# A change to a kernel

A Trainium2 kernel in Tile for eight cores. Each change is traced through the code before it is run; then its result is given, and at the end why.

## The inputs

From the reference program:

~~~python
kernel_name = 'mk_seq_preln_d1_jaxref_r4_6e9f82'
~~~

The reference program's inputs, by name, type and shape, before any split over the cores:

~~~text
L0_attn_u: bfloat16 [4, 2048, 256]
L0_attn_W_in: bfloat16 [1024, 256]
L0_attn_b_in: bfloat16 [1024]
L0_attn_W_x: bfloat16 [48, 512]
L0_attn_b_x: bfloat16 [48]
L0_attn_W_dt: bfloat16 [512, 16]
L0_attn_b_dt: bfloat16 [512]
L0_attn_A_log: bfloat16 [512, 16]
L0_attn_D: bfloat16 [512]
L0_attn_W_out: bfloat16 [256, 512]
L0_attn_b_out: bfloat16 [256]
L0_ffn_Wg: bfloat16 [4, 256]
L0_ffn_bg: bfloat16 [4]
L0_ffn_Wi: bfloat16 [1024, 256]
L0_ffn_Wo: bfloat16 [256, 1024]
L0_ffn_A: bfloat16 [4, 4, 256]
L0_ffn_B: bfloat16 [4, 1024, 4]
~~~

## The kernel

This version passes the check below.

~~~python
import concourse.bass as bass
import concourse.tile as tile
from concourse import mybir
F32 = mybir.dt.float32
BF = mybir.dt.bfloat16
U32 = mybir.dt.uint32
ALU = mybir.AluOpType
ACT = mybir.ActivationFunctionType
ENG = mybir.EngineType
ALL8 = [list(range(8))]
T = 2048
SIZES = [256, 512, 512, 512, 256]
STARTS = [sum(SIZES[:i]) for i in range(len(SIZES))]
NCH = len(SIZES)
MAXC = 512
RECV_BASE = [64, 0, 64, 0, 96]
RECV_TILE = [1, 0, 0, 1, 1]
def input_shard_spec():
    return {
        "L0_attn_W_dt": ("hbm", None),
        "L0_attn_b_dt": ("hbm",),
        "L0_attn_A_log": ("hbm", None),
        "L0_attn_D": ("hbm",),
        "L0_attn_W_out": (None, "hbm"),
    }
def kernel(tc, ins, outs):
    nc = tc.nc
    out = outs[0]
    u = ins["L0_attn_u"]
    W_in = ins["L0_attn_W_in"]
    b_in = ins["L0_attn_b_in"]
    pid = nc.sync.snap(nc.sync.partition_id())
    bat = nc.sync.snap(pid // 2)
    half = nc.sync.snap(pid % 2)
    from contextlib import ExitStack
    with ExitStack() as es:
        C = es.enter_context(tc.tile_pool(name="const", bufs=1))
        W = es.enter_context(tc.tile_pool(name="work", bufs=2))
        P = es.enter_context(tc.tile_pool(name="psum", bufs=1, space=bass.MemoryType.PSUM))
        DR = es.enter_context(tc.tile_pool(name="dram", bufs=1, space=bass.MemoryType.DRAM))
        def misc(dtype=F32):
            n = 512 if dtype == F32 else 1024
            return P.tile([128, n], dtype, name="misc", tag="misc", bufs=3)
        u_sb = C.tile([128, 16, 256], BF, name="u_sb")
        win_x = W.tile([128, 4, 256], BF, name="win_x", tag="psend", bufs=1)
        wx_nat = C.tile([48, 512], BF, name="wx_nat")
        winh = C.tile([128, 2, 2, 256], BF, name="winh")
        wdt_nat = C.tile([128, 2, 16], BF, name="wdt_nat")
        binx_b = C.tile([128, 4], BF, name="binx_b")
        binh_b = C.tile([128, 2, 2], BF, name="binh_b")
        bx_row = C.tile([1, 3, 32], BF, name="bx_row")
        vec_b = C.tile([128, 2, 2], BF, name="vec_b")
        alog_b = C.tile([128, 2, 16], BF, name="alog_b")
        wout_nat = C.tile([128, 2, 256], BF, name="wout_nat")
        ident = C.tile([128, 128], BF, name="ident")
        ones1 = C.tile([1, 128], BF, name="ones1")
        mhalf = C.tile([128, 16], F32, name="mhalf")
        iota16 = C.tile([128, 4, 4], F32, name="iota16")
        wi_nat = W.tile([128, 8, 256], BF, name="wi_nat", tag="hs", bufs=2)
        wo_nat = W.tile([128, 2, 1024], BF, name="wo_nat", tag="hs", bufs=2)
        bm_nat = C.tile([128, 8, 4, 4], BF, name="bm_nat")
        ag_nat = C.tile([128, 256], BF, name="ag_nat")
        bg_row = C.tile([1, 24], BF, name="bg_row")
        bo_row = C.tile([1, 256], BF, name="bo_row")
        ures = C.tile([128, 8, 256], BF, name="ures")
        unT = C.tile([128, 2, T], BF, name="unT")
        dt = C.tile([128, 2, T], F32, name="dt")
        sz = C.tile([128, 2, T], BF, name="sz")
        A_sb = C.tile([128, 2, 16], F32, name="A_sb")
        vec = C.tile([128, 2, 2], F32, name="vec")
        binh = C.tile([128, 2, 2], F32, name="binh")
        bdbc = C.tile([96, 1], F32, name="bdbc")
        dD = C.tile([128, 2, 128], BF, name="dD")
        mv = C.tile([128, 16, 2], F32, name="mv")
        rstd = C.tile([128, 16], F32, name="rstd")
        wxT = C.tile([128, 4, 96], BF, name="wxT")
        wf = C.tile([128, 2, 96], BF, name="wf")
        winT = C.tile([128, 2, 2, 2, 128], BF, name="winT")
        wdtT = C.tile([16, 2, 128], BF, name="wdtT")
        woutT = C.tile([128, 2, 256], BF, name="woutT")
        wiT = C.tile([128, 8, 2, 128], BF, name="wiT")
        woT = C.tile([128, 8, 256], BF, name="woT")
        bmT = C.tile([128, 1024], BF, name="bmT")
        agT = C.tile([128, 2, 24], BF, name="agT")
        laT = C.tile([128, 2, 256], BF, name="laT")
        la = [C.tile([128, 2, 128], BF, name=f"la{i}") for i in range(2)]
        cdram = [DR.tile([16, SIZES[c]], BF, name=f"cdram{c}") for c in range(NCH)]
        recvt = [C.tile([128, 8, 256], BF, name=f"recvt{i}") for i in range(2)]
        recv = [recvt[RECV_TILE[c]][RECV_BASE[c]:RECV_BASE[c] + SIZES[c] // 8] for c in range(NCH)]
        every = [nc.dram_tensor(f"every{c}", [SIZES[c] // 256, 8, 8, 16, 256], BF) for c in range(NCH)]
        cc = es.enter_context(tc.collective(
            replica_groups=ALL8, sems=2 * NCH,
            shared_outs=[r[:] for r in recvt] + [e[:, :, :, :, :] for e in every]))
        sems = cc.sems
        ub = u[bass.ds(bat, 1), :, :].rearrange("o (j p) k -> p (o j) k", p=128)
        def blocks(c):
            return range(STARTS[c] // 128, (STARTS[c] + SIZES[c]) // 128)
        def cols(c):
            return slice(STARTS[c], STARTS[c] + SIZES[c])
        def load_u(c):
            b = blocks(c)
            nc.sync.dma_start(out=u_sb[:, b.start:b.stop, :], in_=ub[:, b.start:b.stop, :])
        def load_ures(c):
            j0 = STARTS[c] // 256
            nt = SIZES[c] // 128
            m = 16 * nt
            src = u[:, cols(c), :].rearrange("b (t r i) k -> r b t i k", r=8, i=16)
            for b in range(4):
                j, v = divmod(b * m, 128)
                nc.sync.dma_start(out=ures[v:v + m, j0 + j, :],
                                  in_=src[bass.ds(pid, 1), b].rearrange("o t i k -> (o t) i k"))
        xs = {}
        dtxT = {}
        dtx = {}
        Bt = {}
        dbc = {}
        Cb = {}
        Dg = {}
        def ln_stats(c, bl):
            sts = []
            for j in bl:
                sts.append(W.tile([128, 6], F32, name="st", bufs=4))
                nc.vector.bn_stats(out=sts[-1][:], in_=u_sb[:, j, :])
            for st, j in zip(sts, bl):
                nc.vector.bn_aggr(out=mv[:, j, :], in_=st[:])
            ve = W.tile([128, 4], F32, name="ve", bufs=2)
            n = len(bl)
            nc.vector.tensor_scalar(out=ve[:, 0:n], in0=mv[:, bl.start:bl.stop, 1], scalar1=1e-5, scalar2=None,
                                    op0=ALU.add)
            nc.gpsimd.tensor_tensor(out=rstd[:, bl.start:bl.stop], in0=ve[:, 0:n], in1=mhalf[:, 0:n], op=ALU.pow)
        nbias = C.tile([128, 16], F32, name="nbias")
        uns = {}
        def ln_norm(c, bl):
            b0 = blocks(c).start
            if bl.start == b0:
                uns[c] = W.tile([128, 4, 256], BF, name="un", bufs=1)
            nc.vector.scalar_tensor_tensor(out=nbias[:, bl.start:bl.stop], in0=mv[:, bl.start:bl.stop, 0], scalar=-1.0,
                                           in1=rstd[:, bl.start:bl.stop], op0=ALU.mult, op1=ALU.mult)
            for j in bl:
                if c == 0:
                    nc.vector.tensor_scalar(out=uns[c][:, j - b0, :], in0=u_sb[:, j, :], scalar1=rstd[:, j:j + 1],
                                            scalar2=nbias[:, j:j + 1], op0=ALU.mult, op1=ALU.add)
                else:
                    nc.scalar.activation(uns[c][:, j - b0, :], u_sb[:, j, :], ACT.Identity, scale=rstd[:, j:j + 1],
                                         bias=nbias[:, j:j + 1])
        def ln_T(c):
            n = len(blocks(c))
            un = uns[c]
            ps = misc(BF)
            v = ps[:, 0:n * 256].rearrange("p (b t) -> p b t", b=2)
            for i in range(n):
                for kb in range(2):
                    nc.tensor.transpose(v[:, kb, i * 128:(i + 1) * 128], un[:, i, kb * 128:(kb + 1) * 128], ident[:])
            nc.scalar.copy(out=unT[:, :, cols(c)], in_=v)
        def do_dbc(c):
            n = SIZES[c]
            ps = misc()
            for kb in range(2):
                nc.tensor.matmul(ps[0:96, 0:n], lhsT=wf[:, kb, :], rhs=unT[:, kb, cols(c)],
                                 start=kb == 0, stop=kb == 1)
            d = W.tile([96, MAXC], BF, name="dbc", bufs=4)
            dbc[c] = d
            nc.scalar.activation(d[:, 0:n], ps[0:96, 0:n], ACT.Identity, bias=bdbc[:])
            nc.sync.dma_start(out=cdram[c][:], in_=d[64:80, 0:n])
        def do_bt(c):
            nb = SIZES[c] // 128
            ps = misc(BF)
            v = ps[:, 0:nb * 16].rearrange("p (b n) -> p b n", b=nb)
            for j in range(nb):
                nc.tensor.transpose(v[:, j, :], dbc[c][32:48, j * 128:(j + 1) * 128], ident[32:48, 32:48])
            t_ = W.tile([128, 4, 16], BF, name="Bt", bufs=2)
            Bt[c] = t_
            nc.vector.tensor_copy(out=t_[:, 0:nb], in_=v)
        def softplus(c, q):
            n = SIZES[c]
            ps = misc()
            nc.tensor.matmul(ps[:, 0:n], lhsT=wdtT[:, q, :], rhs=dbc[c][0:16, 0:n], start=True, stop=True)
            nc.scalar.activation(dt[:, q, cols(c)], ps[:, 0:n], ACT.Softplus, bias=vec[:, 0, q:q + 1])
        def silu(c, q):
            n = SIZES[c]
            ps = misc()
            for kb in range(2):
                nc.tensor.matmul(ps[:, 0:n], lhsT=winT[:, 1, q, kb, :], rhs=unT[:, kb, cols(c)],
                                 start=kb == 0, stop=kb == 1)
            nc.scalar.activation(sz[:, q, cols(c)], ps[:, 0:n], ACT.Silu, bias=binh[:, 1, q:q + 1])
        def do_x(c, q):
            n = SIZES[c]
            if q == 0:
                xs[c] = W.tile([128, 2, MAXC], BF, name="xs", bufs=2)
            ps = misc()
            for kb in range(2):
                nc.tensor.matmul(ps[:, 0:n], lhsT=winT[:, 0, q, kb, :], rhs=unT[:, kb, cols(c)],
                                 start=kb == 0, stop=kb == 1)
            nc.scalar.activation(xs[c][:, q, 0:n], ps[:, 0:n], ACT.Identity, bias=binh[:, 0, q:q + 1])
        def do_dtx(c, q):
            n = SIZES[c]
            nb = n // 128
            if q == 0:
                dtx[c] = W.tile([128, 2, MAXC], BF, name="dtx", bufs=1)
                dtxT[c] = W.tile([128, 2, 4, 128], BF, name="dtxT", bufs=2)
            nc.vector.tensor_tensor(out=dtx[c][:, q, 0:n], in0=dt[:, q, cols(c)], in1=xs[c][:, q, 0:n], op=ALU.mult)
            ps = misc(BF)
            v = ps[:, 0:n].rearrange("p (b t) -> p b t", b=nb)
            for j in range(nb):
                nc.tensor.transpose(v[:, j, :], dtx[c][:, q, j * 128:(j + 1) * 128], ident[:])
            nc.scalar.copy(out=dtxT[c][:, q, 0:nb], in_=v)
        def do_cb(c, g):
            n = SIZES[c]
            t_ = W.tile([128, 4, MAXC], BF, name="Cb", bufs=3)
            Cb[c, g] = t_
            src = cdram[c][4 * g:4 * g + 4, :].unsqueeze(0).to_broadcast([128, 4, n])
            nc.sync.dma_start(out=t_[:, :, 0:n], in_=src)
        def do_diag(c, g):
            nb = SIZES[c] // 128
            d = W.tile([128, 4, 4, 128], BF, name="Dg", bufs=3)
            Dg[c, g] = d
            nc.gpsimd.affine_select(
                out=d[:, 0:nb], in_=Bt[c][:, 0:nb, 4 * g:4 * g + 4].unsqueeze(3).to_broadcast([128, nb, 4, 128]),
                pattern=[[0, nb], [0, 4], [1, 128]], base=0, channel_multiplier=-1,
                compare_op=ALU.is_equal, fill=0.0)
        def weights2(a):
            ps5 = misc(BF)
            v = ps5[:, 0:512].rearrange("p (q b m) -> p q b m", q=2, b=2)
            for q in range(2):
                for kb in range(2):
                    nc.tensor.transpose(v[:, q, kb, :], winh[:, a, q, kb * 128:(kb + 1) * 128], ident[:])
            nc.scalar.copy(out=winT[:, a], in_=v)
        def weights3():
            ps = misc(BF)
            v = ps[:, 0:512].rearrange("p (q b m) -> p q b m", q=2, b=2)
            for o in range(2):
                for q in range(2):
                    nc.tensor.transpose(v[:, q, o, :], wout_nat[:, o, q * 128:(q + 1) * 128], ident[:])
            nc.scalar.copy(out=woutT[:].rearrange("p q (o m) -> p q o m", o=2), in_=v)
        def weights4():
            for h in range(2):
                ps = misc(BF)
                v = ps[:].rearrange("p (f b m) -> p f b m", f=4, b=2)
                for f in range(4):
                    for kb in range(2):
                        nc.tensor.transpose(v[:, f, kb, :], wi_nat[:, 4 * h + f, kb * 128:(kb + 1) * 128], ident[:])
                nc.scalar.copy(out=wiT[:, 4 * h:4 * h + 4], in_=v)
                yield
            for h in range(2):
                ps = misc(BF)
                v = ps[:].rearrange("p (f o m) -> p f o m", f=4, o=2)
                for f in range(4):
                    for o in range(2):
                        fb = 4 * h + f
                        nc.tensor.transpose(v[:, f, o, :], wo_nat[:, o, fb * 128:(fb + 1) * 128], ident[:])
                nc.scalar.copy(out=woT[:, 4 * h:4 * h + 4].rearrange("p f (o m) -> p f o m", o=2), in_=v)
                yield
            ps = misc(BF)
            for f in range(8):
                nc.tensor.transpose(ps[0:16, f * 128:(f + 1) * 128],
                                    bm_nat[:, f].rearrange("p e r -> p (e r)"), ident[:])
            nc.scalar.copy(out=bmT[0:16, :], in_=ps[0:16, :])
            nc.sync.dma_start(out=bmT[64:80, :], in_=bmT[0:16, :])
            nc.sync.dma_start(out=bmT[96:112, :], in_=bmT[0:16, :])
            yield
            ps = misc(BF)
            v = ps[:, 0:256].rearrange("p (b m) -> p b m", b=2)
            for kb in range(2):
                nc.tensor.transpose(v[:, kb, :], ag_nat[:, kb * 128:(kb + 1) * 128], ident[:])
            nc.scalar.copy(out=agT[:], in_=v[:, :, 0:24])
            yield
        yz = {}
        def outproj(c):
            nt = SIZES[c] // 128
            ps_send = W.tile([128, 4, 256], BF, name="psend", tag="psend", bufs=1)
            for t2 in range(nt // 2):
                ps = misc()
                for k in range(2):
                    t = 2 * t2 + k
                    for q in range(2):
                        nc.tensor.matmul(ps[:, k * 256:(k + 1) * 256], lhsT=yz[c][:, q, t * 128:(t + 1) * 128],
                                         rhs=woutT[:, q, :], start=q == 0, stop=q == 1)
                nc.scalar.copy(out=ps_send[:, 2 * t2:2 * t2 + 2, :], in_=ps[:].rearrange("p (k d) -> p k d", k=2))
                yield
            inc = cc.remote_dma_broadcast_einops(recv[c], ps_send[:, 0:nt, :], remote_sem=sems[2 * c],
                                                 rearrange="R (S p) t d -> S (t p) R d", sizes={"p": 16})
            cc.wait_inc(sems[2 * c], inc, acquire=[recv[c]])
            yield
        def ffn(c):
            J = SIZES[c] // 256
            N = J * 128
            m = SIZES[c] // 8
            b0 = RECV_BASE[c]
            rv = recvt[RECV_TILE[c]]
            j0 = STARTS[c] // 256
            vb = 4 // J
            def residual(px):
                nc.tensor.matmul(px[:, 0:J * 256], lhsT=ident[:],
                                 rhs=ures[:, j0:j0 + J].rearrange("p j k -> p (j k)"),
                                 start=True, stop=False, skip_group_check=True)
                for j in range(J):
                    nc.tensor.matmul(px[:, j * 256:(j + 1) * 256], lhsT=ones1[:], rhs=bo_row[:], start=False,
                                     stop=False, skip_group_check=True)
                for j in range(J):
                    for bp in range(vb):
                        o = px[m * bp:m * bp + m, j * 256:(j + 1) * 256]
                        for r in range(2):
                            nc.tensor.matmul(o, lhsT=ident[b0:b0 + m, b0:b0 + m],
                                             rhs=rv[b0:b0 + m, 2 * (vb * j + bp) + r, :],
                                             start=False, stop=r == 1, skip_group_check=True,
                                             **({} if J == 2 else {"tile_position": (b0, m * bp)}))
            px = misc()
            residual(px)
            x1 = W.tile([128, 2, 256], F32, name="x1", bufs=2)
            nc.scalar.copy(out=x1[:, 0:J].rearrange("p j k -> p (j k)"), in_=px[:, 0:J * 256])
            yield
            mv2 = W.tile([128, 2, 2], F32, name="mv2", bufs=2)
            sts = []
            for j in range(J):
                sts.append(W.tile([128, 6], F32, name="st", bufs=4))
                nc.vector.bn_stats(out=sts[-1][:], in_=x1[:, j, :])
            for j in range(J):
                nc.vector.bn_aggr(out=mv2[:, j, :], in_=sts[j][:])
            ve = W.tile([128, 2], F32, name="ve2", bufs=2)
            nc.vector.tensor_scalar(out=ve[:, 0:J], in0=mv2[:, 0:J, 1], scalar1=1e-5, scalar2=None, op0=ALU.add)
            rs = W.tile([128, 2], F32, name="rs2", bufs=2)
            nc.gpsimd.tensor_tensor(out=rs[:, 0:J], in0=ve[:, 0:J], in1=mhalf[:, 0:J], op=ALU.pow)
            yield
            xn = W.tile([128, 2, 256], BF, name="xn", bufs=1)
            nb2 = W.tile([128, 2], F32, name="nb2", bufs=2)
            nc.vector.scalar_tensor_tensor(out=nb2[:, 0:J], in0=mv2[:, 0:J, 0], scalar=-1.0, in1=rs[:, 0:J],
                                           op0=ALU.mult, op1=ALU.mult)
            for j in range(J):
                if c == NCH - 1:
                    nc.vector.tensor_scalar(out=xn[:, j, :], in0=x1[:, j, :], scalar1=rs[:, j:j + 1],
                                            scalar2=nb2[:, j:j + 1], op0=ALU.mult, op1=ALU.add)
                else:
                    nc.scalar.activation(xn[:, j, :], x1[:, j, :], ACT.Identity, scale=rs[:, j:j + 1],
                                         bias=nb2[:, j:j + 1])
            ps = misc(BF)
            v = ps[:, 0:2 * N].rearrange("p (b t) -> p b t", b=2)
            for j in range(J):
                for kb in range(2):
                    nc.tensor.transpose(v[:, kb, j * 128:(j + 1) * 128], xn[:, j, kb * 128:(kb + 1) * 128], ident[:])
            xnT = W.tile([128, 2, 256], BF, name="xnT", bufs=2)
            nc.scalar.copy(out=xnT[:, :, 0:N], in_=v)
            yield
            pg = misc()
            g = pg[:, 0:64].rearrange("p (j m) -> p j m", j=2)
            for j in range(J):
                for kb in range(2):
                    nc.tensor.matmul(g[:, j, 0:24], lhsT=xnT[:, kb, j * 128:(j + 1) * 128], rhs=agT[:, kb, :],
                                     start=kb == 0, stop=False)
                nc.tensor.matmul(g[:, j, 0:24], lhsT=ones1[:], rhs=bg_row[:], start=False, stop=True)
            yield
            lg = W.tile([128, 2, 24], F32, name="lg", bufs=2)
            nc.vector.tensor_copy(out=lg[:, 0:J], in_=g[:, 0:J, 0:24])
            m8 = W.tile([128, 2, 8], F32, name="m8", bufs=2)
            ix = W.tile([128, 2, 8], U32, name="ix", bufs=2)
            ixf = W.tile([128, 2, 8], F32, name="ixf", bufs=2)
            for j in range(J):
                nc.vector.max(out=m8[:, j, :], in_=lg[:, j, 16:24])
            for j in range(J):
                nc.vector.max_index(out=ix[:, j, :], in_max=m8[:, j, :], in_values=lg[:, j, 16:24])
            nm = W.tile([128, 2], F32, name="nm", bufs=2)
            nc.vector.tensor_scalar(out=nm[:, 0:J], in0=m8[:, 0:J, 0], scalar1=-1.0, scalar2=None, op0=ALU.mult)
            nc.vector.tensor_copy(out=ixf[:, 0:J], in_=ix[:, 0:J])
            lab = la[c % 2]
            for j in range(J):
                for s in range(2):
                    nc.vector.scalar_tensor_tensor(
                        out=lab[:, j, 64 * s:64 * s + 16], in0=iota16[:].rearrange("p e r -> p (e r)"),
                        scalar=ixf[:, j, s:s + 1], in1=lg[:, j, 0:16], op0=ALU.is_equal, op1=ALU.mult)
            nc.vector.tensor_scalar(out=lab[:, 0:J, 96:112], in0=lab[:, 0:J, 0:16], scalar1=-1.0, scalar2=None,
                                    op0=ALU.mult)
            pl = misc(BF)
            for j in range(J):
                nc.tensor.transpose(pl[:, j * 128:(j + 1) * 128], lab[:, j, :], ident[:])
            nc.scalar.copy(out=laT[0:64, 0, 0:N], in_=pl[0:64, 0:N])
            nc.scalar.copy(out=laT[64:128, 1, 0:N], in_=pl[64:128, 0:N])
            e8 = W.tile([128, 2, 4], F32, name="e8", bufs=2)
            ss = W.tile([128, 2], F32, name="ss", bufs=2)
            for j in range(J):
                nc.scalar.activation(e8[:, j, :], m8[:, j, 0:4], ACT.Exp, bias=nm[:, j:j + 1],
                                     accum_out=ss[:, j:j + 1])
            yield
            wa = W.tile([128, 2], F32, name="wa", bufs=2)
            wb = W.tile([128, 2], F32, name="wb", bufs=2)
            hs = [None, None]
            nf = 4 // J
            def ffn1():
                kf = 4 // J
                for s in range(2):
                    hs[s] = W.tile([128, 8, 256], BF, name="hs", tag="hs", bufs=2)
                ph = {}
                def second(i):
                    for k in range(kf):
                        f = kf * i + k
                        nc.tensor.matmul(ph[i][:, k * N:(k + 1) * N], lhsT=bmT[:, f * 128:(f + 1) * 128],
                                         rhs=laT[:, 1, 0:N], start=False, stop=True, skip_group_check=True)
                    relu(1, i)
                def relu(s, i):
                    nc.scalar.activation(hs[s][:, kf * i:kf * i + kf, 0:N],
                                         ph[i][:, 0:512].rearrange("p (k t) -> p k t", k=kf), ACT.Relu)
                for i in range(8 // kf + 1):
                    if i:
                        second(i - 1)
                    if i < 8 // kf:
                        ph[i] = misc()
                        for k in range(kf):
                            f = kf * i + k
                            o = ph[i][:, k * N:(k + 1) * N]
                            for kb in range(2):
                                nc.tensor.matmul(o, lhsT=wiT[:, f, kb, :], rhs=xnT[:, kb, 0:N],
                                                 start=k == 0 and kb == 0, stop=False, skip_group_check=True)
                            nc.tensor.matmul(o, lhsT=bmT[:, f * 128:(f + 1) * 128],
                                             rhs=laT[:, 0, 0:N], start=False, stop=True, skip_group_check=True)
                        relu(0, i)
                    yield
            po = [None, None]
            def ffn2(s):
                po[s] = misc()
                for j in range(J):
                    for f in range(8):
                        nc.tensor.matmul(po[s][:, j * 256:(j + 1) * 256], lhsT=hs[s][:, f, j * 128:(j + 1) * 128],
                                         rhs=woT[:, f, :], start=f == 0, stop=f == 7)
                    yield
            o_sb = W.tile([128, 2, 256], BF, name="o_sb", bufs=1)
            tw = [None, None]
            def addw(s):
                w_ = wa if s == 0 else wb
                if c == NCH - 1:
                    dst = x1 if s == 0 else o_sb
                    for j in range(J):
                        nc.vector.scalar_tensor_tensor(out=dst[:, j, :], in0=po[s][:, j * 256:(j + 1) * 256],
                                                       scalar=w_[:, j:j + 1], in1=x1[:, j, :], op0=ALU.mult,
                                                       op1=ALU.add)
                    return
                tw[s] = W.tile([128, 2, 256], BF, name="tw", bufs=2)
                for j in range(J):
                    nc.scalar.activation(tw[s][:, j, :], po[s][:, j * 256:(j + 1) * 256], ACT.Copy,
                                         scale=w_[:, j:j + 1])
            g1 = ffn1()
            next(g1)
            nc.vector.reciprocal(out=wa[:, 0:J], in_=ss[:, 0:J])
            nc.vector.tensor_tensor(out=wb[:, 0:J], in0=e8[:, 0:J, 1], in1=wa[:, 0:J], op=ALU.mult)
            yield
            yield from g1
            yield from ffn2(0)
            addw(0)
            yield from ffn2(1)
            addw(1)
            if c < NCH - 1:
                pf = misc()
                residual(pf)
                for s in range(2):
                    nc.tensor.matmul(pf[:, 0:J * 256], lhsT=ident[:], rhs=tw[s][:, 0:J].rearrange("p j k -> p (j k)"),
                                     start=False, stop=s == 1, skip_group_check=True)
                nc.scalar.copy(out=o_sb[:, 0:J].rearrange("p j k -> p (j k)"), in_=pf[:, 0:J * 256])
                yield
            inc = 0
            for j in range(J):
                inc += cc.remote_dma_broadcast_einops(every[c][j], o_sb[:, j, :], remote_sem=sems[2 * c + 1],
                                                      repeat="R (a p) k -> S a R p k", sizes={"p": 16})
            cc.wait_inc(sems[2 * c + 1], inc, acquire=[every[c][:, :, :, :, :]])
            yield
            if c < NCH - 1:
                yield from idle(4)
            nc.sync.dma_start(out=out[:, cols(c), :],
                              in_=every[c][:, :, :, :, :].rearrange("j (v t) r i k -> (j v) (t r i) k", v=4 // J))
            yield
        pairs = [(c, g, n2, q) for c in range(NCH) for g in range(4) for n2 in range(2) for q in range(2)]
        NP = len(pairs)
        at = {}
        pbt = {}
        ht = {}
        hct = {}
        yps = {}
        def st_E(s):
            if not 0 <= s < NP:
                return
            c, g, n2, q = pairs[s]
            for k in range(2):
                n = 4 * g + 2 * n2 + k
                a = W.tile([128, MAXC], F32, name="a", bufs=8)
                at[s, k] = a
                nc.scalar.activation(a[:, 0:SIZES[c]], dt[:, q, cols(c)], ACT.Exp, scale=A_sb[:, q, n:n + 1])
        def st_B(s, k):
            if not 0 <= s < NP:
                return
            c, g, n2, q = pairs[s]
            pb = P.tile([128, MAXC], F32, name="pb", bufs=3)
            pbt[s, k] = pb
            for j in range(SIZES[c] // 128):
                nc.tensor.matmul(pb[:, j * 128:(j + 1) * 128], lhsT=dtxT[c][:, q, j, :],
                                 rhs=Dg[c, g][:, j, 2 * n2 + k, :], start=True, stop=True)
        def st_S(s, k):
            if not 0 <= s < NP:
                return
            c, g, n2, q = pairs[s]
            n = SIZES[c]
            if k == 0:
                ht[s] = W.tile([128, 2, MAXC], BF, name="h", bufs=18)
            init = 0.0 if c == 0 else ht[s - 16][:, k, SIZES[c - 1] - 1:SIZES[c - 1]]
            nc.vector.tensor_tensor_scan(out=ht[s][:, k, 0:n], data0=at.pop((s, k))[:, 0:n],
                                         data1=pbt.pop((s, k))[:, 0:n], initial=init, op0=ALU.mult, op1=ALU.add)
        def st_M(s, eng):
            c, g, n2, q = pairs[s]
            n = SIZES[c]
            hc = W.tile([128, 2, MAXC], BF, name="hc", bufs=5)
            hct[s] = hc
            eng.tensor_tensor(out=hc[:, :, 0:n], in0=ht[s][:, :, 0:n], in1=Cb[c, g][:, 2 * n2:2 * n2 + 2, 0:n],
                              op=ALU.mult)
        def st_Y(s):
            if not 0 <= s < NP:
                return
            c, g, n2, q = pairs[s]
            n = SIZES[c]
            hc = hct.pop(s)
            if (g, n2) == (0, 0):
                yps[c, q] = P.tile([128, MAXC], F32, name=f"y{q}", bufs=1)
                nc.tensor.matmul(yps[c, q][:, 0:n], lhsT=dD[:, q, :], rhs=xs[c][:, q, 0:n], start=True, stop=False)
            last = (g, n2) == (3, 1)
            for k in range(2):
                nc.tensor.matmul(yps[c, q][:, 0:n], lhsT=ident[:], rhs=hc[:, k, 0:n], start=False, stop=last and k == 1)
        def st_Z(s):
            if not 0 <= s < NP:
                return
            c, g, n2, q = pairs[s]
            if (g, n2) == (3, 1):
                n = SIZES[c]
                if q == 0:
                    yz[c] = W.tile([128, 2, MAXC], BF, name="yz", bufs=1)
                nc.vector.tensor_tensor(out=yz[c][:, q, 0:n], in0=yps[c, q][:, 0:n], in1=sz[:, q, cols(c)],
                                        op=ALU.mult)
                if q == 1:
                    A.append(outproj(c))
                    A.append(idle(4))
                    A.append(ffn(c))
        def idle(n):
            for _ in range(n):
                yield
        def step(qu):
            while qu:
                try:
                    next(qu[0])
                    return True
                except StopIteration:
                    qu.pop(0)
            return False
        def seq(*fs):
            for f in fs:
                f()
                yield
        def prep_ln(c):
            bl = blocks(c)
            for i in range(0, len(bl), 2):
                ln_stats(c, bl[i:i + 2])
                yield
            for i in range(0, len(bl), 2):
                ln_norm(c, bl[i:i + 2])
                if i + 2 < len(bl):
                    yield
            ln_T(c)
            yield
            do_dbc(c)
            yield
        def prep_x(c):
            do_x(c, 0)
            do_bt(c)
            yield
            do_x(c, 1)
            yield
        def prep_dtx(c):
            for q in range(2):
                do_dtx(c, q)
                yield
        def act_batch(sp, sl):
            for c in sp:
                for q in range(2):
                    softplus(c, q)
            for c in sl:
                for q in range(2):
                    silu(c, q)
            yield
        A = []
        B = []
        def late_loads():
            ld = nc.sync.dma_start
            yield load_u(2)
            yield ld(out=wout_nat[:], in_=ins["L0_attn_W_out"][:, :].rearrange("(o p) k -> p o k", p=128))
            yield load_u(3)
            yield load_u(4)
            yield ld(out=wi_nat[:], in_=ins["L0_ffn_Wi"][:, :].rearrange("(f p) k -> p f k", p=128))
            yield ld(out=wo_nat[:], in_=ins["L0_ffn_Wo"][:, :].rearrange("(o p) f -> p o f", p=128))
            for e in range(4):
                yield ld(out=bm_nat[:, :, e, :], in_=ins["L0_ffn_B"][e].rearrange("(f p) r -> p f r", p=128))
            yield ld(out=ag_nat[0:16, :], in_=ins["L0_ffn_A"][:, :, :].rearrange("e r d -> (e r) d"))
            yield ld(out=ag_nat[16:20, :], in_=ins["L0_ffn_Wg"][:, :])
            yield ld(out=bg_row[:, 16:20], in_=ins["L0_ffn_bg"][:].rearrange("(o e) -> o e", o=1))
            yield ld(out=bo_row[:], in_=ins["L0_attn_b_out"][:].rearrange("(o e) -> o e", o=1))
            for c in range(NCH):
                yield load_ures(c)
        with tc.manual_schedule():
            nc.scalar.dma_start(out=wx_nat[:], in_=ins["L0_attn_W_x"][:, :])
            load_u(0)
            nc.scalar.dma_start(out=win_x[:], in_=W_in[0:512, :].rearrange("(i p) k -> p i k", p=128))
            wv = W_in[:, :].rearrange("(a h q p) k -> h p a q k", a=2, h=2, q=2)
            bv = b_in[:].rearrange("(a h q p) -> h p a q", a=2, h=2, q=2)
            def load_winh(a):
                nc.sync.dma_start(out=winh[:, a], in_=wv[bass.ds(half, 1), :, a].rearrange("o p q k -> (o p) q k"))
            def load_binh(a):
                nc.sync.dma_start(out=binh_b[:, a], in_=bv[bass.ds(half, 1), :, a].rearrange("o p q -> (o p) q"))
            load_winh(0)
            nc.vector.memset(bx_row[:], 0.0)
            nc.scalar.dma_start(out=alog_b[:], in_=ins["L0_attn_A_log"][:, :].rearrange("(q p) r -> p q r", p=128))
            nc.scalar.dma_start(out=binx_b[:], in_=b_in[0:512].rearrange("(i p) -> p i", p=128))
            nc.scalar.dma_start(out=bx_row[:, :, 0:16],
                                in_=ins["L0_attn_b_x"][:].rearrange("(o i m) -> o i m", o=1, i=3))
            nc.sync.dma_start(out=wdt_nat[:], in_=ins["L0_attn_W_dt"][:, :].rearrange("(q p) r -> p q r", p=128))
            nc.scalar.dma_start(out=vec_b[:, 0, :], in_=ins["L0_attn_b_dt"][:].rearrange("(q p) -> p q", p=128))
            nc.scalar.dma_start(out=vec_b[:, 1, :], in_=ins["L0_attn_D"][:].rearrange("(q p) -> p q", p=128))
            load_binh(0)
            load_u(1)
            load_winh(1)
            load_binh(1)
            nc.gpsimd.memset(ident[:], 1.0)
            nc.gpsimd.affine_select(out=ident[:], in_=ident[:], pattern=[[1, 128]], base=0, channel_multiplier=-1,
                                    compare_op=ALU.is_equal, fill=0.0)
            nc.gpsimd.memset(mhalf[:], -0.5)
            nc.vector.memset(wxT[:], 0.0)
            nc.vector.memset(ones1[:], 1.0)
            nc.scalar.preload_act_table(ACT.Exp)
            ps = misc(BF)
            v = ps[:, 0:192].rearrange("p (i m) -> p i m", i=4)
            for i in range(4):
                nc.tensor.transpose(v[:, i, :], wx_nat[:, i * 128:(i + 1) * 128], ident[0:48, 0:48])
            nc.vector.tensor_copy(out=wxT[:].rearrange("p i (s m) -> p i s m", s=3)[:, :, :, 0:16],
                                  in_=v.rearrange("p i (s m) -> p i s m", s=3))
            ps2 = misc()
            for kb in range(2):
                for i in range(4):
                    nc.tensor.matmul(ps2[:, kb * 96:(kb + 1) * 96], lhsT=win_x[:, i, kb * 128:(kb + 1) * 128],
                                     rhs=wxT[:, i, :], start=i == 0, stop=i == 3)
            nc.vector.tensor_copy(out=wf[:], in_=ps2[:, 0:192].rearrange("p (b m) -> p b m", b=2))
            ln_stats(0, blocks(0))
            weights2(0)
            nc.scalar.activation(A_sb[:].rearrange("p q n -> p (q n)"), alog_b[:].rearrange("p q n -> p (q n)"), ACT.Exp)
            nc.scalar.preload_act_table(ACT.Softplus)
            ps3 = misc()
            for i in range(4):
                nc.tensor.matmul(ps3[0:96, 0:1], lhsT=wxT[:, i, :], rhs=binx_b[:, i:i + 1], start=i == 0, stop=False)
            nc.tensor.matmul(ps3[0:96, 0:1], lhsT=bx_row[:].rearrange("p i m -> p (i m)"), rhs=ones1[:, 0:1],
                             start=False, stop=True)
            nc.vector.tensor_copy(out=bdbc[:], in_=ps3[0:96, 0:1])
            ps4 = misc(BF)
            v = ps4[0:16, 0:256].rearrange("p (q m) -> p q m", q=2)
            for q in range(2):
                nc.tensor.transpose(v[:, q, :], wdt_nat[:, q, :], ident[:])
            nc.vector.tensor_copy(out=wdtT[:], in_=v)
            ln_norm(0, blocks(0))
            ln_T(0)
            nc.vector.tensor_scalar(out=A_sb[:], in0=A_sb[:], scalar1=-1.0, scalar2=None, op0=ALU.mult)
            nc.vector.tensor_copy(out=vec[:], in_=vec_b[:])
            nc.vector.tensor_copy(out=binh[:, 0], in_=binh_b[:, 0])
            do_dbc(0)
            softplus(0, 0)
            softplus(0, 1)
            do_bt(0)
            do_diag(0, 0)
            do_cb(0, 0)
            do_x(0, 0)
            do_x(0, 1)
            do_dtx(0, 0)
            do_dtx(0, 1)
            do_cb(0, 1)
            for q in range(2):
                nc.gpsimd.tensor_scalar(out=dD[:, q, :], in0=ident[:], scalar1=vec[:, 1, q:q + 1], scalar2=None,
                                        op0=ALU.mult)
            nc.gpsimd.iota(iota16[:], pattern=[[1, 4], [0, 4]], base=0, channel_multiplier=0,
                           allow_small_or_imprecise_dtypes=True)
            nc.gpsimd.memset(ag_nat[:], 0.0)
            nc.gpsimd.memset(bmT[:], 0.0)
            nc.gpsimd.memset(laT[:], 0.0)
            nc.gpsimd.memset(bg_row[:, 0:16], 0.0)
            nc.gpsimd.memset(bg_row[:, 20:24], -1e30)
            for t_ in la:
                nc.vector.memset(t_[:], 0.0)
            def binh1():
                nc.vector.tensor_copy(out=binh[:, 1], in_=binh_b[:, 1])
                weights2(1)
            LD = [late_loads()]
            BQ = {c: [] for c in range(NCH)}
            BQ[0] = [seq(binh1), prep_ln(1), prep_x(1), act_batch([1], [0]), prep_dtx(1), seq(weights3), weights4()]
            BQ[1] = [prep_ln(2), prep_x(2), act_batch([2], [1]), prep_dtx(2)]
            BQ[2] = [prep_ln(3), prep_ln(4), prep_x(3), act_batch([3, 4], [2, 3, 4]), prep_dtx(3)]
            BQ[3] = [prep_x(4), prep_dtx(4)]
            for s in range(3):
                st_E(s)
            st_B(0, 0)
            st_B(0, 1)
            for s in range(NP + 4):
                c, g, n2, q = pairs[s] if s < NP else (NCH, 0, 0, 0)
                i = s % 16
                if s < NP and i == 0:
                    B.extend(BQ[c])
                st_E(s + 3)
                st_B(s + 1, 0)
                st_Y(s - 3)
                st_S(s, 0)
                if A:
                    step(A)
                else:
                    step(B)
                st_B(s + 1, 1)
                st_S(s, 1)
                st_Z(s - 3)
                if s < NP:
                    if i % 4 == 0 and s // 4 + 1 < 4 * NCH:
                        do_diag((s // 4 + 1) // 4, (s // 4 + 1) % 4)
                    on_dve = s >= NP - 2
                    st_M(s, nc.vector if on_dve else nc.gpsimd)
                    gi = s // 4 + 2
                    if i % 4 == 1 and gi // 4 < NCH:
                        if gi // 4 == c or i >= 8:
                            do_cb(gi // 4, gi % 4)
                if c >= 2:
                    step(B) or step(A)
                elif c == 1:
                    step(B)
                step(LD)
            while step(A):
                pass
~~~

## The check

Each version is built for the chip and then run in the instruction-level simulator with its race detector on. The run must end, and the outputs must be finite and agree with the reference within bounds. A version can fail by a data race, a semaphore race, a deadlock, NaN or inf, wrong values, a read of memory that it has not written, or a refusal by the build. The simulator fills memory that was never written with NaN and refuses most reads of bytes that still belong to an earlier tile. Tile gives a tile its slot at its first write; tiles of one tag take their slots in the order in which the code first writes them, while other ready work may be reordered; a deadlock over slots is found when the kernel is built. The race detector takes semaphore waits and drains, with what follows from them, as order. Queue order serves between TensorE's matmuls and transposes, except in the row-tile case below; on another engine it does not order a compute instruction's write after an earlier compute instruction's read, whatever the distance. It also counts as data races, when nothing orders them, two engines on one PSUM bank and 32-partition quadrant, reads included; two matmuls from different row tiles of one tiling mode into one bank and quadrant; and two Pool instructions in which different Q7 cores both read or both write the same 16 partitions, the cores being counted from each operand's start partition. A wait on an engine's compute instruction covers its earlier compute instructions. Most reads of SBUF or PSUM bytes last written under another tensor's name are refused, padding included.

## Change 1, to the kernel above

~~~diff
--- before.py
+++ after.py
@@ -395,11 +395,13 @@
                                          rhs=laT[:, 1, 0:N], start=False, stop=True, skip_group_check=True)
                     relu(1, i)
                 def relu(s, i):
-                    nc.scalar.activation(hs[s][:, kf * i:kf * i + kf, 0:N],
-                                         ph[i][:, 0:512].rearrange("p (k t) -> p k t", k=kf), ACT.Relu)
+                    o = hs[s][:, kf * i:kf * i + kf, 0:N]
+                    v = ph[i][:, 0:512].rearrange("p (k t) -> p k t", k=kf)
+                    if s == 1 and c == NCH - 1:
+                        nc.vector.tensor_scalar(out=o, in0=v, scalar1=0.0, scalar2=None, op0=ALU.max)
+                    else:
+                        nc.scalar.activation(o, v, ACT.Relu)
                 for i in range(8 // kf + 1):
-                    if i:
-                        second(i - 1)
                     if i < 8 // kf:
                         ph[i] = misc()
                         for k in range(kf):
@@ -411,6 +413,8 @@
                             nc.tensor.matmul(o, lhsT=bmT[:, f * 128:(f + 1) * 128],
                                              rhs=laT[:, 0, 0:N], start=False, stop=True, skip_group_check=True)
                         relu(0, i)
+                    if i:
+                        second(i - 1)
                     yield
             po = [None, None]
             def ffn2(s):
@@ -529,8 +533,9 @@
                 nc.vector.tensor_tensor(out=yz[c][:, q, 0:n], in0=yps[c, q][:, 0:n], in1=sz[:, q, cols(c)],
                                         op=ALU.mult)
                 if q == 1:
-                    A.append(outproj(c))
-                    A.append(idle(4))
+                    if not A:
+                        A.append(idle(4))
+                    A.insert(0, outproj(c))
                     A.append(ffn(c))
         def idle(n):
             for _ in range(n):
@@ -585,7 +590,8 @@
             yield load_u(2)
             yield ld(out=wout_nat[:], in_=ins["L0_attn_W_out"][:, :].rearrange("(o p) k -> p o k", p=128))
             yield load_u(3)
-            yield load_u(4)
+            for c in range(4, NCH):
+                yield load_u(c)
             yield ld(out=wi_nat[:], in_=ins["L0_ffn_Wi"][:, :].rearrange("(f p) k -> p f k", p=128))
             yield ld(out=wo_nat[:], in_=ins["L0_ffn_Wo"][:, :].rearrange("(o p) f -> p o f", p=128))
             for e in range(4):
@@ -688,8 +694,13 @@
             BQ = {c: [] for c in range(NCH)}
             BQ[0] = [seq(binh1), prep_ln(1), prep_x(1), act_batch([1], [0]), prep_dtx(1), seq(weights3), weights4()]
             BQ[1] = [prep_ln(2), prep_x(2), act_batch([2], [1]), prep_dtx(2)]
-            BQ[2] = [prep_ln(3), prep_ln(4), prep_x(3), act_batch([3, 4], [2, 3, 4]), prep_dtx(3)]
+            BQ[2] = [prep_ln(3), prep_ln(4), prep_x(3), act_batch([3, 4], [2, 3]), prep_dtx(3)]
             BQ[3] = [prep_x(4), prep_dtx(4)]
+            if NCH > 5:
+                BQ[3] += [prep_ln(5), act_batch([5], [4, 5])]
+                BQ[4] = [prep_x(5), prep_dtx(5)]
+            else:
+                BQ[3] += [act_batch([], [4])]
             for s in range(3):
                 st_E(s)
             st_B(0, 0)
~~~

### Trace

1. The diff, hunk by hunk.
 - `relu(s, i)`: for `s == 1` in the last chunk, the drain of `ph[i]` (tag `misc`, PSUM, 3 slots) into `hs[1]` moves from ScalarE to VectorE.
 - `second(i - 1)` moves from the head of trip i to its tail, after `ph[i] = misc()` and `relu(0, i)`.
 - `st_Z`: `outproj(c)` goes to the front of queue `A`. `idle(4)` is added only if `A` is empty. `ffn(c)` is still appended. This touches `psend`, `yz`, `recv[c]` and `sems[2 * c]`.
 - `late_loads`: `load_u(4)` becomes a loop over `range(4, NCH)`.
 - `BQ`: the silu of chunk 4 moves from the batch in `BQ[2]` to a new `act_batch([], [4])` at the end of `BQ[3]`. The `NCH > 5` branch is dead.

2. Is the VectorE relu legal? `nc.vector.tensor_scalar(out=o, in0=v, scalar1=0.0, scalar2=None, op0=ALU.max)` has one PSUM tensor input (fp32) and a bf16 SBUF output. The Trainium skill's PSUM page limits a VectorE instruction to one tensor input from PSUM, and there is one here. For c = 4: J = 1, N = 128, kf = 4. `o` is `hs[1][:, 4i:4i+4, 0:128]`, shape [128, 4, 128]; `v` is [128, 4, 128]. The shapes match, both start at partition 0, and max with 0.0 is the same function as Relu. Legal.

3. Could the new engine collide in PSUM? On `ph[i]` the sequence is: PE writes, ACT reads (`relu(0, i)`), PE adds (`second(i)`), DVE reads (`relu(1, i)`). Each step depends on the one before through the same tile, so Tile places a wait at each change of engine. The next tile in that bank waits for the release, which depends on every accessor, DVE included. No unordered pair on a bank.

4. The moved `second`, run by hand for J = 2 (kf = 2, `range(5)`).
 - Trip 0: `ph[0]` is written, `relu(0, 0)`, yield.
 - Trip 1: `ph[1]` is written, `relu(0, 1)`, then `second(0)` adds into `ph[0]` and `relu(1, 0)` reads it, yield.
 - Trip 3: `ph[3]`, `relu(0, 3)`, `second(2)`.
 - Trip 4: only `second(3)`.
 For J = 1 (`range(3)`): trip 0 writes `ph[0]`; trip 1 writes `ph[1]` and then runs `second(0)`; trip 2 runs `second(1)`. Every `ph` gets exactly one `second`, and all eight f rows of both `hs` tiles are written before `ffn2`.

5. Do the accumulation bits survive the new order? `ph[i]` opens with `start=k == 0 and kb == 0`, which clears bits in its own bank. `ph[i-1]` is a separate live tile, and two live PSUM tiles never share a bank. So `second(i-1)` with `start=False` still finds its bits set over all kf*N = 512 columns and adds. The sums are unchanged.

6. Can the three `misc` slots run out, now that two `ph` tiles overlap? Inside a trip, `ph[i-1]` and `ph[i]` are live: two. At each yield only `ph[i]` is live, as only `ph[i-1]` was carried across before. The other holders:
 - `outproj` writes and copies its `ps` before its yield.
 - `ln_T`, `do_dbc`, `do_bt`, `softplus`, `silu`, `do_x`, `do_dtx` and `weights4` each drain their tile before any yield.
 - In `ffn`, `pg` and `po[s]` cross yields, but not at the same time as a `ph`: `g` is read into `lg` before `ffn1` starts, and `po` follows `yield from g1`.
 Only one `ffn` is ever started, because the queue runs the front generator and later `ffn`s are appended. A paused `ffn(c-1)` holds one slot, and `outproj(c)` needs one at a time. A multi-tile `act_batch` beside a paused `ph` takes and frees the other two slots in turn, which the former code also had to do. The peak is two of three in a trip. No deadlock over these slots.

7. `hs` has two slots, shared with `wi_nat` and `wo_nat`. First writes: `relu(0, 0)` for `hs[0]`, then `relu(1, 0)` for `hs[1]`, now after `relu(0, 1)`. That keeps the order in which the tiles are made. `weights4` must have read `wi_nat` and `wo_nat` earlier. BQ[0] counts 1+5+2+1+2+1+6 = 18 steps: 16 run for s = 0..15 and two at s = 16. Chunk 0 reaches `A` only at s = 18. Closed.

8. Queue `A` under the insertion. At s = 18: `A` is empty, gets `idle`, then `outproj(0)` in front, then `ffn(0)`; the same as before. At s = 34 (st_Z(31)), if `ffn(0)` is unfinished: `[outproj(1), ffn(0), ffn(1)]`. The insertion happens in `st_Z`, never inside `step`, so `qu.pop(0)` removes only the generator that ended. At the end, s = 82 inserts `outproj(4)`, and `while step(A)` drains the rest. Each `outproj(c)` precedes its `ffn(c)`.

9. Does the early `outproj(c)` overwrite something `ffn(c-1)` still needs? `residual(pf)` of the paused chunk rereads its receive rows. The regions are: c0 tile 1 rows 64..95; c1 tile 0 rows 0..63; c2 tile 0 rows 64..127; c3 tile 1 rows 0..63; c4 tile 1 rows 96..127. All are disjoint, so an incoming broadcast for chunk c touches no rows of chunk c-1. `psend` has one slot: its next first write waits for the earlier send's read, which depends on nothing later. `yz` (one slot) is now released sooner.

10. Semaphores and the cross-core order. `sems[2 * c]` and `sems[2 * c + 1]` are separate for each chunk, and in each generator the send and its `cc.wait_inc` stand in one step, with no yield between them. All eight cores run the same order, and a wait on `sems[2c]` needs only the peers' `outproj(c)`, which none of them places behind a later wait. The body of `cc` is not printed; the printed lines show neither a shared counter nor a cycle.

11. The silu of chunk 4: BQ[3] is `prep_x(4)` (2 steps), `prep_dtx(4)` (2) and the new batch (1). For c >= 2 one B step comes at every s, so it runs at about s = 52. It reads `unT` of chunk 4, written by `prep_ln(4)` in BQ[2], and `binh[:, 1]`, written by `binh1`. `sz` of chunk 4 is first read in `st_Z` for pair 78, at s = 81. Softplus of chunk 4 stays in BQ[2], before `st_E(64)` at s = 61. Written in time.

12. `late_loads` yields the same loads in the same order; its local `c` is reassigned by the later `load_ures` loop. No effect.

13. Weighing. No fault was found. The riskiest new access is `second(i - 1)` writing an older `ph` after a newer one is open; `def misc` with `bufs=3` closes it, with at most two live. Next is the early send, which the disjoint `RECV_BASE`/`RECV_TILE` rows close. What remains is the unprinted behaviour of `cc` under the new order of sends. The forecast is a pass.

Verdict before the run: it passes the check (chance of passing: 87 in 100).

### Result

The version passed the check.

## Why change 1 passed

A near version read memory that it had not written, or went out of bounds:

~~~text
concourse.bass_interp.WorkerFailure: Worker process crashed during simulation: 1 (exit code 1), 2 (exit code 1), 3 (exit code 1), 4 (exit code 1), 5 (exit code 1), 6 (exit code 1), 7 (exit code 1), 8 (exit code 1)
Worker 1 raised RuntimeError: Attempt to read data for sbuf tensor u_sb_107 (id: 6) accessed memory that's uninitialized
(The other workers' errors are in this exception's `raised`, and on stderr.)
~~~

From that version to this one:

~~~diff
--- before.py
+++ after.py
@@ -10,10 +10,10 @@
 ALL8 = [list(range(8))]
 T = 2048
-SIZES = [256, 512, 512, 256, 256, 256]
+SIZES = [256, 512, 512, 512, 256]
 STARTS = [sum(SIZES[:i]) for i in range(len(SIZES))]
 NCH = len(SIZES)
 MAXC = 512
-RECV_BASE = [64, 0, 64, 96, 0, 32]
-RECV_TILE = [1, 0, 0, 1, 1, 1]
+RECV_BASE = [64, 0, 64, 0, 96]
+RECV_TILE = [1, 0, 0, 1, 1]
 def input_shard_spec():
     return {
@@ -591,5 +591,6 @@
             yield ld(out=wout_nat[:], in_=ins["L0_attn_W_out"][:, :].rearrange("(o p) k -> p o k", p=128))
             yield load_u(3)
-            yield load_u(4)
+            for c in range(4, NCH):
+                yield load_u(c)
             yield ld(out=wi_nat[:], in_=ins["L0_ffn_Wi"][:, :].rearrange("(f p) k -> p f k", p=128))
             yield ld(out=wo_nat[:], in_=ins["L0_ffn_Wo"][:, :].rearrange("(o p) f -> p o f", p=128))
~~~

The change holds where a chunk's rows of `u_sb` must be loaded before `ln_stats(c)` reads them; the rule (most reads of unwritten SBUF are refused) comes from the check and the message. With `SIZES = [256, 512, 512, 512, 256]`, `load_u(0)` to `load_u(4)` cover blocks 0–1, 2–5, 6–9, 10–13 and 14–15, all 16. `for c in range(4, NCH)` runs once, so the loads equal the old ones.

The near version had six chunks, and the branch `if NCH > 5:` queued `prep_ln(5)`, but its load list ended at `yield load_u(4)`. Blocks 14–15 (rows from 1792) were never loaded, and `bn_stats` on `u_sb[:, j, :]` likely raised "sbuf tensor u_sb_107 ... uninitialized"; the message names the tensor, not the instruction. By the code, either differing hunk alone would remove this read; the loop with six chunks is not run here.

The other risks close in the code. `ph[i - 1]`, which `second(i - 1)` writes, keeps its own `misc` slot while `ph[i]` opens, two of three. The early `outproj(c)` writes rows disjoint from those `residual(pf)` rereads: tile 1 rows 64–95, 0–63 and 96–127, tile 0 rows 0–63 and 64–127. The moved silu of chunk 4 is issued near s = 52, before `st_Z` reads `sz` at s = 81.

The trace in hindsight. The forecast was right. Step 12 covers the line on which the near version fell: the same loads in the same order, though it did not list the blocks of `u_sb`. Steps 6 and 9 decided the two reordered pieces, and recounting gives the same figures: two live `ph` tiles, five disjoint row ranges. Step 7's 18 steps and step 11's s = 52 and s = 81 also recount. Step 8's "if `ffn(0)` is unfinished" does occur: about 16 of 23 queue steps are done by s = 34. Step 10 rested partly on the unprinted body of `cc`. The result settles that doubt for the simulator: the announced counts met their waits. It settles nothing for a chip.

To carry over. When a change lets a chunk list grow, recount every hand-written per-chunk call, such as `load_u(4)`, against the new number of chunks, and check that each chunk's load comes before its first read.
